# A change to a kernel

A Trainium2 kernel in raw Bass. Each change is traced through the code before it is run; then its result is given, and at the end why.

## The inputs

The reference program's inputs, by name, type and shape:

~~~text
x: float32 [32, 56, 128]
ctx_1024: float32 [32, 1500, 128]
fside_1x16xSxS2_0: float32 [1, 16, 56, 1500]
g_xattn: float32 [2]
g_ffn: float32 [2]
L0_xattn_w_out: float32 [128, 128]
L0_ffn_router_w: float32 [128, 8]
L0_ffn_router_b: float32 [8]
L0_ffn_W1: float32 [8, 128, 64]
L0_ffn_b1: float32 [8, 64]
L0_ffn_W2: float32 [8, 64, 128]
L0_ffn_b2: float32 [8, 128]
L1_xattn_scale_factor: float32 []
L1_ffn_W_router: float32 [128, 8]
L1_ffn_b_router: float32 [8]
L1_ffn_W1: float32 [8, 128, 512]
L1_ffn_b1: float32 [8, 512]
L1_ffn_W2: float32 [8, 512, 128]
L1_ffn_b2: float32 [8, 128]
~~~

## The kernel

This version passes the check below. Parts that the changes do not touch are left out, as marked.

~~~python
from contextlib import ExitStack
import concourse.bass as bass
from concourse import mybir
ACT = mybir.ActivationFunctionType
ALU = mybir.AluOpType
AX = mybir.AxisListType
F32 = mybir.dt.float32
F16 = mybir.dt.float16
P = 128
B, S, D, S2 = 32, 56, 128, 1500
H = 16
HD = D // H
T = B * S
ROWS = H * S
TILES = ROWS // P
KP = 125
KC = S2 // KP
TH = 3
KT = S2 // TH
CT = KC // TH
KE = KP + 1
KTE = CT * KE
GH = 4
NG = H // GH
GR = GH * S
GD = GH * HD
TERMS = 3
STACKED = 16 * TERMS * NG
ST = TERMS * GD
# ... lines 30 to 40 left out
def pieces(t):
    out, r = [], t * P
    while r < (t + 1) * P:
        g = r // GR
        n = min((g + 1) * GR, (t + 1) * P) - r
        at = r - t * P
        if n < P:
            n = 64 if n >= 64 and at % 64 == 0 else 32
        out.append((g, r, n))
        r += n
    return out
def flamingo(nc, x, ctx_, bias, g_xattn, g_ffn, w_out, r_w0, r_b0, w1_0, b1_0, w2_0, b2_0, scale1,
             r_w1, r_b1, w1_1, b1_1, w2_1, b2_1, ident, ident16, diag4, diag4h, row_q, row_head,
             sel0, sel1, mean_w, rank, out):
    with ExitStack() as stack:
        def sb(name, shape, dt=F32):
            return stack.enter_context(nc.sbuf_tensor(name, shape, dt))
        def sem(name):
            return stack.enter_context(nc.semaphore(name))
        resid = sb("resid", [P, T])
        normed = sb("normed", [P, T])
        bias_sb = sb("bias_sb", [P, TILES, S2])
# ... lines 63 to 68 stand in the diff
        qst = sb("qst", [P, NG, T], F16)
        qbd = sb("qbd", [P, 2, ROWS], F16)
        h16 = k16[:, :, :].rearrange("p a n -> p (a n)")[:, 0:T]
        l16 = kT16[:, :, :].rearrange("p a n -> p (a n)")[:, 0:T]
        mx = sb("mx", [P, 2, TH])
        negmax = sb("negmax", [P, 2])
        rowsum = sb("rowsum", [P, 2, TILES])
        rs16 = sb("rs16", [P, 2, TILES], F16)
        rsel = sb("rsel", [P, 2, TILES, S], F16)
        o_mask = sb("o_mask", [P, GH, S])
        o_sum = sb("o_sum", [P, S])
        r_inv = sb("r_inv", [P, S])
        comb = sb("comb", [P, S])
        wout_sb = sb("wout_sb", [P, D])
        id_sb = sb("id_sb", [P, P])
        id16_sb = sb("id16_sb", [P, P], F16)
        diag4_sb = sb("diag4_sb", [P, GH])
        diag4h_sb = sb("diag4h_sb", [P, GH], F16)
        rowq_sb = sb("rowq_sb", [P, TILES, S], F16)
        rowhead_sb = sb("rowhead_sb", [P, TILES, P], F16)
        sel0_sb = sb("sel0_sb", [E, E // 2, P])
        sel1_sb = sb("sel1_sb", [E, E, P])
        mean_sb = sb("mean_sb", [P, P])
# ... lines 92 to 99 left out
        w20_sb = sb("w20_sb", [P, E // 2, D])
# ... lines 101 to 105 left out
        b2_sb = sb("b2_sb", [E, 2, D])
        bias_flat = bias_sb[:, :, :].rearrange("p a n -> p (a n)")
        w11_sb = bias_flat[:, 0:E * F1].rearrange("p (e f) -> p e f", e=E)
        w21_sb = bias_flat[:, E * F1:2 * E * F1].rearrange("p (e k d) -> p e k d", e=E, k=F1 // P)
        rt = [sb(f"rt{i}", [P, TT, E]) for i in range(4)]
        rm = sb("rm", [P, 4, TT])
        wT = sb("wT", [E, T])
        sq = ptT[:, 0:T]
        rstd = ptT[:, T:2 * T]
        mix = ptT[:, 2 * T:2 * T + 12 * TQ].rearrange("p (s n) -> p s n", n=TQ)
        k2T = ptT[:, 0:4 * S2].rearrange("p (r u n) -> p r u n", r=2, u=2)
        p2T = ptT[:, 4 * S2:4 * S2 + KC * P].rearrange("p (c n) -> p c n", n=P)
        kst_f = kst[:, :, :].rearrange("p a n -> p (a n)").bitcast(F32)
        kv2 = [[kv[:, 0, :], kv[:, 1, :]], [kst_f[:, 0:KC * D], kst_f[:, KC * D:2 * KC * D]]]
        q2 = sb("q2", [P, 2, 2, HALF])
        o2 = sb("o2", [P, D])
        r2 = sb("r2", [P, 1])
        xin = sc[:, :, :].rearrange("p a n -> p (a n)")[:, 0:T].rearrange("p (i d) -> p i d", d=D)
        ps_s = stack.enter_context(nc.psum_tensor("ps_s", [P, TH, BANK], F32))
        ps_t = stack.enter_context(nc.psum_tensor("ps_t", [P, TH, BANK], F32))
        ps_o = stack.enter_context(nc.psum_tensor("ps_o", [P, BANK], F32))
        ps_m = stack.enter_context(nc.psum_tensor("ps_m", [P, BANK], F32))
        ps_kt = ps_m[:, :].bitcast(F16).rearrange("p (a n) -> p a n", a=2)
# ... lines 129 to 134 stand in the diff
        xT_raw = sem("xT_raw")
        xT_done = sem("xT_done")
        b1_raw = sem("b1_raw")
        b1_done = sem("b1_done")
        eps_set = sem("eps_set")
        gates_done = sem("gates_done")
        ln_mean = sem("ln_mean")
        ln_cent = sem("ln_cent")
        ln_sq = sem("ln_sq")
        ln_var = sem("ln_var")
        ln_std = sem("ln_std")
        ln_inv = sem("ln_inv")
        ln_done = sem("ln_done")
# ... lines 148 to 160 stand in the diff
        negmaxed = sem("negmaxed")
        probs = sem("probs")
        t_raw = sem("t_raw")
        t_act = sem("t_act")
# ... lines 165 to 171 stand in the diff
        projected = sem("projected")
        updated = sem("updated")
        logits = sem("logits")
        route_step = sem("route_step")
        route_exp = sem("route_exp")
        routed = sem("routed")
        wT_raw = sem("wT_raw")
        wT_done = sem("wT_done")
        hidden0 = sem("hidden0")
        spread0 = sem("spread0")
        gelu_done = sem("gelu_done")
        weighted = sem("weighted")
        y_part = sem("y_part")
        mixed0 = sem("mixed0")
        w1_in = sem("w1_in")
        hidden1 = sem("hidden1")
        hid_act = sem("hid_act")
        hid_dve = sem("hid_dve")
        spread1 = sem("spread1")
        spread_out = sem("spread_out")
        b2_sum = sem("b2_sum")
        acc_set = sem("acc_set")
        y_done = sem("y_done")
        y_mul = sem("y_mul")
        y_add = sem("y_add")
        mixed1 = sem("mixed1")
        ctx2_in = [[sem(f"ctx2_in{r}{u}") for u in range(2)] for r in range(2)]
        q2_zero = sem("q2_zero")
        q2_done = sem("q2_done")
        t2_raw = sem("t2_raw")
        e2_act = sem("e2_act")
        e2_dve = sem("e2_dve")
        scored2 = sem("scored2")
        negmax2 = sem("negmax2")
        probs2 = sem("probs2")
        pv2 = sem("pv2")
        inv2 = sem("inv2")
        normal2 = sem("normal2")
        o2_raw = sem("o2_raw")
        updated2 = sem("updated2")
# ... lines 212 to 220 stand in the diff
            (sel0_sb[:, :, :], sel0), (sel1_sb[:, :, :], sel1), (rank_sb[:, :], rank),
            (rw_sb[:, 0, :], r_w0), (rw_sb[:, 1, :], r_w1),
            (rb_sb[:, 0, :], r_b0.partition_broadcast(P)), (rb_sb[:, 1, :], r_b1.partition_broadcast(P)),
            (w10_sb[:, :, :], w1_0.rearrange("e d f -> d e f")),
            (w20_sb[:, :, :], w2_0.rearrange("(i e) f d -> (e f) i d", e=2)),
            (b1_rows[0:E // 2, :], b1_0.rearrange("(i e) f -> i (e f)", e=2)),
            (b1_rows[E // 2:B1R, :], b1_1.rearrange("e (k p) -> (e k) p", p=P)),
            (b2_sb[:, 0, :], b2_0), (b2_sb[:, 1, :], b2_1),
        ]
# ... lines 230 to 237 stand in the diff
        def var_bank(c):
            return (ps_o if c % 2 else ps_m)[:, 0:TQ]
        def norm_tensor(pe, r):
            sem_in, n_in = NORM_IN[r]
            pe.wait_ge(sem_in, n_in)
            def mean(c):
                if c >= 2:
                    pe.wait_ge(ln_cent, NQ * r + c - 1)
                pe.matmul(ps_t[:, c % 2, 0:TQ], mean_sb[:, :], resid[:, chunk(c)], start=True, stop=True).then_inc(ln_mean, 1)
            def variance(c):
                pe.wait_ge(ln_sq, NQ * r + c + 1)
                if c >= 2:
                    pe.wait_ge(ln_std, NQ * r + c - 1)
                pe.matmul(var_bank(c), mean_sb[:, :], sq[:, chunk(c)], start=True, stop=True).then_inc(ln_var, 1)
            mean(0)
            for c in range(NQ):
                if c + 1 < NQ:
                    mean(c + 1)
                variance(c)
        def norm_scalar(act, r):
            for c in range(NQ):
                act.wait_ge(ln_cent, NQ * r + c + 1)
                act.activation(sq[:, chunk(c)], normed[:, chunk(c)], ACT.Square).then_inc(ln_sq, 1)
# ... lines 261 to 264 left out
        def norm_vector(dve, r):
            for c in range(NQ):
                dve.wait_ge(ln_mean, NQ * r + c + 1)
                dve.tensor_tensor(normed[:, chunk(c)], resid[:, chunk(c)], ps_t[:, c % 2, 0:TQ], ALU.subtract).then_inc(ln_cent, 1)
            for c in range(NQ):
# ... lines 270 to 272 left out
                dve.tensor_tensor(normed[:, chunk(c)], normed[:, chunk(c)], rstd[:, chunk(c)], ALU.mult).then_inc(ln_done, 1)
# ... lines 274 to 276 left out
        def route_tensor(pe, layer):
            pe.wait_ge(ln_done, NQ * (2 * layer + 2))
            for i in range(TT):
                last = pe.matmul(ps_o[:, E * i:E * (i + 1)], normed[:, P * i:P * (i + 1)], rw_sb[:, layer, :], start=True, stop=True)
            last.then_inc(logits, 1)
            pe.wait_ge(routed, layer + 1)
            for i in range(TT):
                last = pe.transpose(four_tiles(i)[0:E, :], rt[2][:, i, :], id_sb[:, :])
# ... lines 285 to 288 left out
        def route_vector(dve, layer):
# ... lines 290 to 296 left out
            def one_hot(dst, src, top):
                link(dve.tensor_reduce(rm[:, top, :], src[:, :, :], axis=AX.X, op=ALU.max))
                link(dve.tensor_tensor(dst[:, :, :], src[:, :, :], per_token(rm[:, top, :]), ALU.is_equal))
                link(dve.tensor_tensor(dst[:, :, :], dst[:, :, :], rank_sb[:, :].unsqueeze(1).broadcast_to([P, TT, E]), ALU.mult))
                link(dve.tensor_reduce(rm[:, 1, :], dst[:, :, :], axis=AX.X, op=ALU.max))
                link(dve.tensor_tensor(dst[:, :, :], dst[:, :, :], per_token(rm[:, 1, :]), ALU.is_equal))
# ... lines 303 to 309 left out
            link(dve.tensor_tensor(rm[:, 2, :], rm[:, 2, :], rm[:, 0, :], ALU.subtract))
# ... lines 311 to 327 left out
        def mixture0_tensor(pe):
# ... lines 329 to 338 left out
            for k in range(NQ * PAIRS):
# ... lines 340 to 342 left out
                pe.matmul(ps_s[:, k % 2, 0:TQ], w10_sb[:, 2 * i:2 * i + 2, :].rearrange("p e f -> p (e f)"),
                          normed[:, chunk(c)], start=True, stop=True).then_inc(hidden0, 1)
# ... lines 345 to 370 left out
        NP2 = B // 2
        def pairs(eng, pair):
            pair(0, 0, 0)
            with eng.Fori(0, (NP2 - 2) // 2) as i:
# ... lines 375 to 381 left out
        def turned_before(p):
            return 0 if isinstance(p, int) and p == 0 else 9 * p - 3
        def second_attention_sync(sp):
            def load(p, r):
                for u in range(2):
                    sp.dma_start(kv2[r][u][0:KP, :].rearrange("p (c d) -> p c d", d=D),
                                 ctx_v[bass.ds(2 * p + u, 1), :, :, :].rearrange("a p c d -> p (a c) d")).then_inc(ctx2_in[r][u], 16)
            sp.wait_ge(attended, B)
            load(0, 0)
            for dst, src in ((w11_sb, w1_1.rearrange("e d f -> d e f")),
                             (w21_sb, w2_1.rearrange("e (k p) d -> p e k d", p=P))):
                sp.dma_start(dst, src).then_inc(w1_in, 16)
            def pair(p, r, k, last=False):
                if not last:
                    if not isinstance(p, int) or p > 0:
                        sp.wait_ge(pv2, p)
                        sp.sem_inc(passed, 1)
                    load(p + 1, 1 - r)
            pairs(sp, pair)
            for c in range(NQ):
                n = min(4, TT - 4 * c)
                sp.wait_ge(out_sb, c + 1)
                sp.dma_start(out.rearrange("b s d -> (b s) d")[4 * P * c:4 * P * c + P * n, :].rearrange("(i p) d -> p i d", p=P),
                             xin[:, 4 * c:4 * c + n, :]).then_inc(stored, 16)
            sp.wait_ge(stored, 16 * NQ)
        def second_attention_pool(pool):
# ... lines 408 to 410 left out
            def queries(p, r):
                pool.tensor_tensor(q2[:, r, :, 0:S], normed[:, bass.ds(2 * S * p, 2 * S)].rearrange("p (u q) -> p u q", u=2),
                                   scale_sb[:, 0:1].unsqueeze(2).broadcast_to([P, 2, S]), ALU.mult).then_inc(q2_done, 1)
            queries(0, 0)
            def pair(p, r, k, last=False):
                if not last:
                    if not isinstance(p, int) or p > 0:
                        pool.wait_ge(scored2, p)
                    queries(p + 1, 1 - r)
            pairs(pool, pair)
        def second_attention_scalar(act):
            def keys_out(p, r):
                for u in range(2):
                    for j in range(2):
                        act.wait_ge(t2_raw, turned_before(p) + TH * u + j + 1)
                        act.activation(k2T[:, r, u, KT * j:KT * (j + 1)], ps_t[:, j, 0:KT], ACT.Copy).then_inc(e2_act, 1)
            act.wait_ge(ln_done, NQ * 3)
            keys_out(0, 0)
            def pair(p, r, k, last=False):
# ... lines 430 to 432 left out
                if not last:
                    keys_out(p + 1, 1 - r)
                for q in range(2):
                    act.wait_ge(t2_raw, 9 * p + (6 if last else 12) + q + 1)
                    act.activation(p2T[0:KP, CT * q:CT * (q + 1), :], ps_t[0:KP, q, :].rearrange("p (c n) -> p c n", n=P),
                                   ACT.Copy).then_inc(e2_act, 1)
            pairs(act, pair)
        def second_attention_vector(dve):
            def keys_out(p, r):
                for u in range(2):
                    dve.wait_ge(t2_raw, turned_before(p) + TH * u + TH)
                    dve.tensor_copy(k2T[:, r, u, 2 * KT:3 * KT], ps_t[:, 2, 0:KT]).then_inc(e2_dve, 1)
# ... lines 445 to 449 left out
            keys_out(0, 0)
            def pair(p, r, k, last=False):
                dve.wait_ge(scored2, p + 1)
                dve.tensor_reduce(negmax[:, 0:1], ps_s[:, :, 0:KT], axis=AX.XY, op=ALU.max, negate=True).then_inc(negmax2, 1)
                if not isinstance(p, int) or p > 0:
                    update(p - 1)
                if not last:
                    keys_out(p + 1, 1 - r)
                dve.wait_ge(t2_raw, 9 * p + (9 if last else 15))
                dve.tensor_copy(p2T[0:KP, 2 * CT:3 * CT, :], ps_t[0:KP, 2, :].rearrange("p (c n) -> p c n", n=P)).then_inc(e2_dve, 1)
# ... lines 460 to 463 left out
                if not isinstance(p, int) or p > 0:
                    dve.wait_ge(o2_raw, p)
                dve.tensor_scalar(o2[:, :], ps_o[:, 0:D], r2[:, 0:1], None, ALU.mult).then_inc(normal2, 1)
            pairs(dve, pair)
            update(NP2 - 1)
        def second_attention_tensor(pe):
            def keys(p, r, k):
                for u in range(2):
                    pe.wait_ge(ctx2_in[r][u], 16 * (k + 1))
                    for j in range(TH):
                        if not isinstance(p, int) or p > 0:
                            if j < 2:
                                pe.wait_ge(e2_act, act_before(p - 1) - 2 + 2 * u + j + 1)
                            else:
                                pe.wait_ge(e2_dve, dve_before(p - 1) + u)
                        elif u == 1:
                            if j < 2:
                                pe.wait_ge(e2_act, j + 1)
                            else:
                                pe.wait_ge(e2_dve, 1)
                        for c in range(CT):
                            cc = CT * j + c
                            last = pe.transpose(ps_t[:, j, KP * c:KP * (c + 1)], kv2[r][u][0:KP, D * cc:D * (cc + 1)], id_sb[0:KP, 0:KP])
                        last.then_inc(t2_raw, 1)
            def turn_output(p):
                pe.wait_ge(normal2, p + 1)
                pe.transpose(ps_m[:, 0:P], o2[:, :], id_sb[:, :]).then_inc(o2_raw, 1)
            keys(0, 0, 0)
            def pair(p, r, k, last=False):
                pe.wait_ge(q2_done, p + 1)
                pe.wait_ge(e2_act, act_before(p) - (2 if not isinstance(p, int) or p > 0 else 0))
                pe.wait_ge(e2_dve, dve_before(p))
                if not isinstance(p, int) or p > 0:
# ... lines 497 to 502 left out
                if not isinstance(p, int) or p > 0:
                    turn_output(p - 1)
                if not last:
                    keys(p + 1, 1 - r, k + r)
                pe.wait_ge(probs2, p + 1)
                for q in range(TH):
# ... lines 509 to 512 left out
                    for c in range(CT):
                        cc = CT * q + c
                        last_mm = pe.transpose(ps_t[0:KP, q, P * c:P * (c + 1)], sc[:, r, KP * cc:KP * (cc + 1)], id_sb[:, :])
# ... lines 516 to 518 left out
                if not isinstance(p, int) or p > 0:
                    pe.wait_ge(normal2, p)
                for c in range(KC):
                    for u in range(2):
                        last_mm = pe.matmul(ps_o[HALF * u:HALF * (u + 1), 0:D], p2T[0:KP, c, HALF * u:HALF * (u + 1)],
                                            kv2[r][u][0:KP, D * c:D * (c + 1)], start=c == 0, stop=c == KC - 1)
# ... lines 525 to 528 left out
        def chunks(eng, body):
            body(0, first=True)
            with eng.Fori(1, NQ) as c:
# ... lines 532 to 538 left out
        def mixture1_tensor(pe):
# ... lines 540 to 542 left out
            def output(k, e, f):
                if f == 0 and (not isinstance(k, int) or k >= 2):
# ... lines 545 to 549 left out
            def body(c, first=False):
                for e in range(E):
                    k = E * c + e
                    start = first and e == 0
                    for f in range(FK):
                        if not start:
                            pe.wait_ge(hid_dve if f % 2 else hid_act, FK // 2 * (k - 1) + f // 2 + 1)
                        pe.matmul(hidden_bank(f), w11_sb[:, e, P * f:P * (f + 1)], normed[:, tokens(c)], start=True, stop=True).then_inc(hidden1, 1)
                        if not start:
                            output(k - 1, (e - 1) % E, f)
                    if not start:
                        pe.wait_ge(spread_out, k)
                        pe.sem_inc(passed, 1)
                    pe.matmul(ps_t[:, 1, 0:TQ], sel1_sb[:, e, :], wT[:, tokens(c)], start=True, stop=True).then_inc(spread1, 1)
                    if e == 0:
                        if not first:
                            pe.wait_ge(acc_set, c)
                            pe.sem_inc(passed, 1)
# ... lines 568 to 572 left out
            for i in range(TT):
                last = pe.transpose(four_tiles(i), resid[:, P * i:P * (i + 1)], id_sb[:, :])
                if i % 4 == 3 or i == TT - 1:
                    last.then_inc(out_raw, 1)
        def mixture1_scalar(act):
            route_scalar(act, 1)
            def body(c, first=False):
                for e in range(E):
                    k = E * c + e
                    for f in range(0, FK, 2):
                        act.wait_ge(hidden1, FK * k + f + 1)
                        if not isinstance(k, int) or k >= 2:
# ... lines 585 to 587 left out
                    if not isinstance(k, int) or k >= 2:
# ... lines 589 to 591 left out
        def mixture1_vector(dve):
            route_vector(dve, 1)
            prod, total = mix[:, 2 * FK + 2, :], mix[:, 2 * FK + 3, :]
            def weigh(k, e):
                dve.wait_ge(y_done, k + 1)
                dve.wait_ge(spread_out, k + 1)
                if not isinstance(k, int) or k >= 1:
# ... lines 599 to 606 left out
            def body(c, first=False):
                for e in range(E):
                    k = E * c + e
                    for f in range(1, FK, 2):
                        dve.wait_ge(hidden1, FK * k + f + 1)
                        if not isinstance(k, int) or k >= 2:
# ... lines 613 to 615 left out
                    if not (first and e == 0):
                        weigh(k - 1, (e - 1) % E)
                    if e == 0:
                        if not first:
                            finish(c - 1)
                            dve.wait_ge(mixed1, c)
                        dve.wait_ge(b2_sum, c + 1)
                        dve.tensor_copy(total, ps_t[:, 2, 0:TQ]).then_inc(acc_set, 1)
                        dve.wait_ge(acc_set, c + 1)
            chunks(dve, body)
            weigh(E * NQ - 1, E - 1)
            finish(NQ - 1)
            for c in range(NQ):
                n = min(4, TT - 4 * c)
                dve.wait_ge(out_raw, c + 1)
                bank = ps_s[:, c, :] if c < TH else ps_t[:, 0, :]
                dve.tensor_copy(xin[:, 4 * c:4 * c + n, :].rearrange("p i d -> p (i d)"), bank[:, 0:P * n]).then_inc(out_sb, 1)
        block = stack.enter_context(nc.Block())
        def batches(eng, batch):
            batch(0, 0, first=True)
            with eng.Fori(0, (B - 2) // 2) as i:
                batch(2 * i + 1, 1)
                batch(2 * i + 2, 0)
# ... lines 639 to 679 stand in the diff
            pool.wait_ge(consts_in, CONSTS)
            pool.wait_ge(ln_done, NQ)
            pool.wait_ge(q_high, 1)
# ... lines 683 to 690 stand in the diff
                for g in range(NG):
                    dst = qbd[0:ST, u, GR * g:GR * (g + 1)].rearrange("p (h q) -> p h q", h=GH)
                    q = qst[0:ST, g, bass.ds(S * b, S)].unsqueeze(1).broadcast_to([ST, GH, S])
                    m = diag4h_sb[0:ST, :].unsqueeze(2).broadcast_to([ST, GH, S])
                    done = pool.tensor_tensor(dst, q, m, ALU.mult)
                done.then_inc(q_ready, 1)
            def row_sums(b, u, first=False):
                pool.wait_ge(probs, TILES * (b + 1))
                if not first:
                    pool.wait_ge(attended, b)
                pool.sem_inc(passed, 1)
                pool.tensor_copy(rs16[:, 0, :], rowsum[:, u, :]).then_inc(rs_part, 1)
                pool.wait_ge(rs_part, 2 * b + 1)
                pool.tensor_tensor(rs16[:, 1, :], rowsum[:, u, :], rs16[:, 0, :], ALU.subtract).then_inc(rs_part, 1)
                pool.wait_ge(rs_part, 2 * b + 2)
                for half in range(2):
                    r = rs16[:, half, :].unsqueeze(2).broadcast_to([P, TILES, S])
                    done = pool.tensor_tensor(rsel[:, half, :, :], rowq_sb[:, :, :], r, ALU.mult)
                done.then_inc(rsel_done, 1)
            for j in range(TH):
                low(0, 0, j, first=True)
            pool.wait_ge(qst_in, STACKED)
# ... lines 713 to 721 stand in the diff
        @block.scalar
        def _(act):
            act.wait_ge(consts_in, CONSTS)
            act.activation(gates[:, :], gates_in[:, :], ACT.Tanh).then_inc(gates_done, 1)
            norm_scalar(act, 0)
            act.wait_ge(ln_done, NQ)
            act.activation(h16, normed[:, :], ACT.Copy).then_inc(q_high, 1)
            def evacuate(b, n, t):
                for q in range(2):
                    act.wait_ge(t_raw, TH * n + q + 1)
                    dst = ptT[0:KP, :].rearrange("p (c r) -> p c r", r=ROWS)
                    act.activation(dst[:, CT * q:CT * (q + 1), P * t:P * (t + 1)],
                                   ps_t[0:KP, q, :].rearrange("p (c r) -> p c r", r=P), ACT.Copy).then_inc(t_act, 1)
            def exponent(n, s, t, u):
                act.wait_ge(negmaxed, n + 1)
                act.activation(sc[:, s, :], sc[:, s, :], ACT.Exp, bias=negmax[:, s:s + 1],
                               accum_out=rowsum[:, u, t:t + 1]).then_inc(probs, 1)
            def batch(b, u, first=False, last=False):
                for t in range(TILES):
                    n = TILES * b + t
                    if not (first and t == 0):
                        evacuate(b, n - 1, (t - 1) % TILES)
                    if t == TILES - 1 and not (first or last):
                        act.wait_ge(rsel_done, b)
                    exponent(n, (u + t) % 2, t, u)
            batches(act, batch)
            evacuate(B - 1, TILES * B - 1, TILES - 1)
            norm_scalar(act, 1)
            mixture0_scalar(act)
            norm_scalar(act, 2)
            second_attention_scalar(act)
            norm_scalar(act, 3)
            mixture1_scalar(act)
        @block.vector
        def _(dve):
            dve.memset(eps_sb[:, :], EPS).then_inc(eps_set, 1)
            for c in range(NQ):
                n = min(4, TT - 4 * c)
                dve.wait_ge(xT_raw, c + 1)
                src = (ps_s[:, c, :] if c < TH else ps_t[:, 0, :])[:, 0:P * n]
                dve.tensor_copy(resid[:, 4 * P * c:4 * P * c + P * n], src).then_inc(xT_done, 1)
            dve.wait_ge(b1_raw, 1)
# ... lines 764 to 778 stand in the diff
                    dve.wait_ge(scored, TH * n + j + 1)
                    if j == 0 and (not isinstance(n, int) or n >= 2):
                        dve.wait_ge(t_raw, TH * (n - 1))
                    dve.sem_inc(passed, 1)
                    dve.tensor_tensor_reduce(
                        out=sc[:, s, KT * j:KT * (j + 1)], in0=ps_s[:, j, 0:KT], in1=bias_sb[:, t, KT * j:KT * (j + 1)],
                        scale=SCALE0, scalar=-3.0e38, op0=ALU.add, op1=ALU.max,
                        accum_out=mx[:, s, j:j + 1]).then_inc(biased, 1)
                dve.wait_ge(biased, TH * (n + 1))
                dve.tensor_reduce(negmax[:, s:s + 1], mx[:, s, :], axis=AX.X, op=ALU.max,
                                  negate=True).then_inc(negmaxed, 1)
            def evacuate(n, t):
                dve.wait_ge(t_raw, TH * (n + 1))
                dst = ptT[0:KP, :].rearrange("p (c r) -> p c r", r=ROWS)
                dve.tensor_copy(dst[:, 2 * CT:3 * CT, P * t:P * (t + 1)],
                                ps_t[0:KP, 2, :].rearrange("p (c r) -> p c r", r=P)).then_inc(t_dve, 1)
            def combine(b):
                dve.wait_ge(attended, b + 1)
                m = diag4_sb[:, :].unsqueeze(2).broadcast_to([P, GH, S])
                dve.tensor_tensor(o_mask[:, :, :], pv_acc.rearrange("p (h q) -> p h q", h=GH), m, ALU.mult).then_inc(comb_step, 1)
                dve.reciprocal(r_inv[:, :], r_acc).then_inc(comb_step, 1)
                dve.wait_ge(comb_step, 3 * b + 1)
                dve.tensor_reduce(o_sum[:, :], o_mask[:, :, :].rearrange("p h q -> p q h"), axis=AX.X, op=ALU.add
                                  ).then_inc(comb_step, 1)
                dve.wait_ge(comb_step, 3 * b + 3)
                dve.tensor_tensor(comb[:, :], o_sum[:, :], r_inv[:, :], ALU.mult).then_inc(combined, 1)
            def update(b):
                dve.wait_ge(projected, b + 1)
                r = resid[:, bass.ds(S * b, S)]
                dve.scalar_tensor_tensor(out=r, in0=ps_m[:, 0:S], scalar=gates[:, 0:1], in1=r,
                                         op0=ALU.mult, op1=ALU.add).then_inc(updated, 1)
            dve.wait_ge(qst_in, STACKED)
            dve.memset(k16[96:P, :, :], 0.0).then_inc(k_zero, 1)
            dve.wait_ge(k_zero, 1)
            for j in range(TH):
                high(0, 0, j)
            for j in range(TH):
                keys_out(0, j)
            dve.wait_ge(bias_in, 16)
            dve.wait_ge(gates_done, 1)
            def batch(b, u, first=False, last=False):
                for t in range(TILES):
                    n = TILES * b + t
                    bias_max(n, (u + t) % 2, t)
                    if not (first and t == 0):
# ... lines 824 to 835 stand in the diff
            update(B - 1)
            norm_vector(dve, 1)
            mixture0_vector(dve)
            norm_vector(dve, 2)
            second_attention_vector(dve)
            norm_vector(dve, 3)
# ... lines 842 to 848 stand in the diff
                dst = (ps_s[:, c, :] if c < TH else ps_t[:, 0, :])[:, P * (i % 4):P * (i % 4 + 1)]
# ... lines 850 to 855 stand in the diff
            def keys(b, j):
                pe.wait_ge(k_low, TH * b + j + 1)
                if isinstance(b, int) and b == 0:
                    if j > 0:
# ... lines 860 to 867 stand in the diff
                        last = pe.transpose(ps_kt[:, half, KE * c:KE * (c + 1)],
                                            k16[0:KE, half, D * cc:D * (cc + 1)], id16_sb[0:KE, 0:KE])
                last.then_inc(kt_raw, 1)
            def scores(b, u, n, t):
                for j in range(TH):
# ... lines 873 to 879 stand in the diff
                        at = r - P * t
                        stack_ = kst[0:ST, u, KTE * (TH * g + j):KTE * (TH * g + j + 1)].rearrange("p (c k) -> p c k", k=KE)
                        last = pe.matmul(ps_s[at:at + m, j, 0:KT], qbd[0:ST, u, r:r + m], stack_[:, :, 0:KP],
                                         start=True, stop=True)
                    last.then_inc(scored, 1)
            def transposes(n, s):
                pe.wait_ge(probs, n + 1)
                for q in range(TH):
                    if not isinstance(n, int) or n > 0:
                        if q < 2:
                            pe.wait_ge(t_act, 2 * (n - 1) + q + 1)
                        else:
                            pe.wait_ge(t_dve, n)
                    for c in range(CT):
                        cc = CT * q + c
                        last = pe.transpose(ps_t[0:KP, q, P * c:P * (c + 1)], sc[:, s, KP * cc:KP * (cc + 1)], id_sb[:, :])
                    last.then_inc(t_raw, 1)
# ... lines 897 to 909 stand in the diff
                        last = pe.matmul(r_acc, rowhead_sb[:, t, :], rsel[:, half, t, :],
                                         start=t == 0 and half == 0, stop=t == TILES - 1 and half == 1)
                last.then_inc(attended, 1)
# ... lines 913 to 919 stand in the diff
            scores(0, 0, 0, 0)
            def batch(b, u, first=False, last=False):
                for t in range(TILES):
                    n = TILES * b + t
                    if t < TILES - 1:
                        scores(b, u, n + 1, t + 1)
                    elif not last:
                        scores(b + 1, 1 - u, n + 1, 0)
# ... lines 928 to 937 stand in the diff
            norm_tensor(pe, 1)
            mixture0_tensor(pe)
            norm_tensor(pe, 2)
            second_attention_tensor(pe)
            norm_tensor(pe, 3)
            mixture1_tensor(pe)
_INS = ["x", "ctx_1024", "fside_1x16xSxS2_0", "g_xattn", "g_ffn", "L0_xattn_w_out", "L0_ffn_router_w",
        "L0_ffn_router_b", "L0_ffn_W1", "L0_ffn_b1", "L0_ffn_W2", "L0_ffn_b2", "L1_xattn_scale_factor",
        "L1_ffn_W_router", "L1_ffn_b_router", "L1_ffn_W1", "L1_ffn_b1", "L1_ffn_W2", "L1_ffn_b2"]
def _constants():
    import numpy as np
    row = np.arange(ROWS).reshape(TILES, P).T
    part = np.arange(P)
    one = {
        "ident": np.eye(P, dtype=np.float32),
        "ident16": np.eye(P, dtype=np.float16),
        "diag4": (part[:, None] % GD // HD == np.arange(GH)).astype(np.float32),
        "diag4h": (part[:ST, None] % GD // HD == np.arange(GH)).astype(np.float16),
        "row_q": (row[:, :, None] % S == np.arange(S)).astype(np.float16),
        "row_head": (row[:, :, None] // S == part // HD).astype(np.float16),
        "sel0": (np.arange(E)[:, None, None] == 2 * np.arange(E // 2)[:, None] + part // F0).astype(np.float32),
        "sel1": np.broadcast_to(np.eye(E, dtype=np.float32)[:, :, None], (E, E, P)).copy(),
        "mean_w": np.full((P, P), 1.0 / D, np.float32),
# ... lines 961 to 963 left out
def kernel(**inputs):
# ... lines 965 to 979 left out
    args.append(nc.dram_tensor("out_dram", (B, S, D), _mybir.dt.float32, kind="ExternalOutput").ap())
# ... lines 981 to 983 left out
~~~

## The check

Each version is built for the chip and then run in the instruction-level simulator with its race detector on. The run must end, and the outputs must be finite and agree with the reference within bounds. A version can fail by a data race, a semaphore race, a deadlock, NaN or inf, wrong values, a read of memory that it has not written, or a refusal by the build. The simulator fills memory that was never written with NaN and refuses most reads of bytes that still belong to an earlier tile.

## Change 1, to the kernel above

~~~diff
--- before.py
+++ after.py
@@ -63,6 +63,7 @@
         ptT = sb("ptT", [P, KC * ROWS])
         sc = sb("sc", [P, 2, S2])
         kv = sb("kv", [P, 2, KC * D])
+        kraw = normed[:, 0:KC * D]
         k16 = sb("k16", [P, 2, KC * D], F16)
         kT16 = sb("kT16", [P, 2, KC * KE], F16)
         kst = sb("kst", [P, 2, NG * KC * KE], F16)
@@ -129,6 +130,7 @@
         pv_acc = ps_o[:, 0:GR]
         r_acc = ps_o[:, 256:256 + S]
         passed = sem("passed")
+        early_in = sem("early_in")
         consts_in = sem("consts_in")
         x_in = sem("x_in")
         bias_in = sem("bias_in")
@@ -148,13 +150,15 @@
         q_high = sem("q_high")
         q_low = sem("q_low")
         qst_in = sem("qst_in")
-        ctx_in = [sem(f"ctx_in{j}") for j in range(TH)]
+        kraw_in = [sem(f"kraw_in{j}") for j in range(TH)]
+        k0_in = [sem(f"k0_in{j}") for j in range(TH)]
+        v_in = sem("v_in")
         k_zero = sem("k_zero")
         k_high = sem("k_high")
         k_low = sem("k_low")
         kt_raw = sem("kt_raw")
         kt_done = sem("kt_done")
-        kst_in = [sem(f"kst_in{j}") for j in range(TH)]
+        kst_in = sem("kst_in")
         q_ready = sem("q_ready")
         scored = sem("scored")
         biased = sem("biased")
@@ -165,7 +169,7 @@
         t_dve = sem("t_dve")
         rs_part = sem("rs_part")
         rsel_done = sem("rsel_done")
-        pv_part = sem("pv_part")
+        values_used = sem("values_used")
         attended = sem("attended")
         comb_step = sem("comb_step")
         combined = sem("combined")
@@ -212,9 +216,9 @@
         out_raw = sem("out_raw")
         out_sb = sem("out_sb")
         stored = sem("stored")
+        early = [(id_sb[:, :], ident), (mean_sb[:, :], mean_w)]
         consts = [
-            (id_sb[:, :], ident), (id16_sb[:, :], ident16), (mean_sb[:, :], mean_w),
-            (diag4_sb[:, :], diag4), (diag4h_sb[0:ST, :], diag4h), (rowq_sb[:, :, :], row_q),
+            (id16_sb[:, :], ident16), (diag4_sb[:, :], diag4), (diag4h_sb[0:ST, :], diag4h), (rowq_sb[:, :, :], row_q),
             (rowhead_sb[:, :, :], row_head), (wout_sb[:, :], w_out),
             (gates_in[:, 0:2], g_xattn.partition_broadcast(P)), (gates_in[:, 2:4], g_ffn.partition_broadcast(P)),
             (scale_sb[:, :], scale1.partition_broadcast(P)),
@@ -230,8 +234,11 @@
         CONSTS = 16 * len(consts)
         ctx_v = ctx_.rearrange("b (c p) d -> b p c d", p=KP)
         bias_v = bias.rearrange("a h q k -> (a h q) k").rearrange("(t p) k -> p t k", p=P)
-        def kv_third(u, j):
-            return kv[0:KP, u, CT * D * j:CT * D * (j + 1)]
+        def third(j):
+            return slice(CT * D * j, CT * D * (j + 1))
+        def raw_keys(b, j):
+            src = kv[:, 0, :] if isinstance(b, int) and b == 0 else kraw
+            return src[0:KP, third(j)]
         NORM_IN = [(xT_done, NQ), (updated, B), (mixed0, NQ), (updated2, B // 2)]
         def chunk(c):
             return slice(TQ * c, TQ * (c + 1))
@@ -639,41 +646,64 @@
             batch(B - 1, 1, last=True)
         @block.sync
         def _(sp):
-            sp.dma_start(xin, x.rearrange("b s d -> (b s) d").rearrange("(i p) d -> p i d", p=P)).then_inc(x_in, 16)
-            for dst, src in consts:
-                sp.dma_start(dst, src).then_inc(consts_in, 16)
-            def load_ctx(b, u, j):
-                sp.dma_start(kv_third(u, j).rearrange("p (c d) -> p c d", d=D),
+            def load_keys(b, j):
+                ready = k0_in[j] if isinstance(b, int) and b == 0 else kraw_in[j]
+                sp.dma_start(raw_keys(b, j).rearrange("p (c d) -> p c d", d=D),
                              ctx_v[bass.ds(b, 1), :, CT * j:CT * (j + 1), :].rearrange("a p c d -> p (a c) d")
-                             ).then_inc(ctx_in[j], 16)
-            def stack_keys(b, u, j, first=False):
-                sp.wait_ge(kt_done, TH * b + j + 1)
-                if not first:
-                    sp.sem_inc(passed, 1)
+                             ).then_inc(ready, 16)
+            def copy_values(b, u):
+                for j in range(TH):
+                    sp.wait_ge(kraw_in[j], 16 * b)
+                    if not isinstance(b, int):
+                        sp.sem_inc(passed, 1)
+                sp.dma_start(kv[0:KP, u, :], kraw[0:KP, :]).then_inc(v_in, 16)
+            def stack_keys(b, u):
+                sp.wait_ge(kt_done, TH * (b + 1))
+                if not isinstance(b, int) or b > 1:
+                    if not isinstance(b, int):
+                        sp.sem_inc(passed, 1)
                     sp.wait_ge(scored, TH * TILES * (b - 1))
                 for term, half in enumerate((0, 0, 1)):
                     for g in range(NG):
-                        sp.dma_start(kst[GD * term:GD * (term + 1), u, KTE * (TH * g + j):KTE * (TH * g + j + 1)],
-                                     kT16[GD * g:GD * (g + 1), half, KTE * j:KTE * (j + 1)]).then_inc(kst_in[j], 16)
+                        sp.dma_start(kst[GD * term:GD * (term + 1), u, KTE * TH * g:KTE * TH * (g + 1)],
+                                     kT16[GD * g:GD * (g + 1), half, :]).then_inc(kst_in, 16)
+            for dst, src in early:
+                sp.dma_start(dst, src).then_inc(early_in, 16)
+            sp.dma_start(xin, x.rearrange("b s d -> (b s) d").rearrange("(i p) d -> p i d", p=P)).then_inc(x_in, 16)
             for j in range(TH):
-                load_ctx(0, 0, j)
+                load_keys(0, j)
+            for dst, src in consts:
+                sp.dma_start(dst, src).then_inc(consts_in, 16)
             sp.dma_start(bias_sb[:, :, :], bias_v).then_inc(bias_in, 16)
             for term, (half, ready) in enumerate(((h16, q_high), (l16, q_low), (h16, q_high))):
                 sp.wait_ge(ready, 1)
                 for g in range(NG):
                     sp.dma_start(qst[GD * term:GD * (term + 1), g, :], half[GD * g:GD * (g + 1), :]).then_inc(qst_in, 16)
             for j in range(TH):
-                stack_keys(0, 0, j, first=True)
-            def batch(b, u, first=False, last=False):
-                if not last:
+                load_keys(1, j)
+            stack_keys(0, 0)
+            def batch(b, u):
+                if not isinstance(b, int) or b > 0:
+                    sp.wait_ge(values_used, b)
+                    if not isinstance(b, int):
+                        sp.sem_inc(passed, 1)
+                copy_values(b + 1, 1 - u)
+                if not isinstance(b, int) or b < B - 2:
+                    sp.wait_ge(v_in, 16 * (b + 1))
+                    if not isinstance(b, int):
+                        sp.sem_inc(passed, 1)
+                    sp.wait_ge(k_low, TH * (b + 2))
+                    if not isinstance(b, int):
+                        sp.sem_inc(passed, 1)
                     for j in range(TH):
-                        if not first:
-                            sp.wait_ge(pv_part, TH * (b - 1) + j + 1)
-                            sp.sem_inc(passed, 1)
-                        load_ctx(b + 1, 1 - u, j)
-                    for j in range(TH):
-                        stack_keys(b + 1, 1 - u, j, first=first)
-            batches(sp, batch)
+                        load_keys(b + 2, j)
+                stack_keys(b + 1, 1 - u)
+            batch(0, 0)
+            with sp.Fori(0, (B - 4) // 2) as i:
+                batch(2 * i + 1, 1)
+                batch(2 * i + 2, 0)
+            batch(B - 3, 1)
+            batch(B - 2, 0)
             second_attention_sync(sp)
         @block.gpsimd
         def _(pool):
@@ -683,8 +713,8 @@
             pool.tensor_tensor(l16, normed[:, :], h16, ALU.subtract).then_inc(q_low, 1)
             def low(b, u, j, first=False):
                 pool.wait_ge(k_high, TH * b + j + 1)
-                s = slice(CT * D * j, CT * D * (j + 1))
-                pool.tensor_tensor(k16[0:KP, 1, s], kv_third(u, j), k16[0:KP, 0, s], ALU.subtract).then_inc(k_low, 1)
+                s = third(j)
+                pool.tensor_tensor(k16[0:KP, 1, s], raw_keys(b, j), k16[0:KP, 0, s], ALU.subtract).then_inc(k_low, 1)
             def queries(b, u, first=False):
                 if not first:
                     pool.wait_ge(scored, TH * TILES * (b - 1))
@@ -713,9 +743,9 @@
             queries(0, 0, first=True)
             def batch(b, u, first=False, last=False):
                 if not last:
-                    queries(b + 1, 1 - u, first=first)
                     for j in range(TH):
                         low(b + 1, 1 - u, j)
+                    queries(b + 1, 1 - u, first=first)
                 row_sums(b, u, first=first)
             batches(pool, batch)
             second_attention_pool(pool)
@@ -764,15 +794,17 @@
             dve.tensor_copy(b1T[:, :], ps_o[:, 0:B1R]).then_inc(b1_done, 1)
             norm_vector(dve, 0)
             def high(b, u, j):
-                dve.wait_ge(ctx_in[j], 16 * (b + 1))
+                if isinstance(b, int) and b == 0:
+                    dve.wait_ge(k0_in[j], 16)
+                else:
+                    dve.wait_ge(kraw_in[j], 16 * b)
                 if not isinstance(b, int) or b > 0:
                     dve.wait_ge(kt_raw, TH * (b - 1) + j + 1)
-                s = slice(CT * D * j, CT * D * (j + 1))
-                dve.tensor_copy(k16[0:KP, 0, s], kv_third(u, j)).then_inc(k_high, 1)
+                dve.tensor_copy(k16[0:KP, 0, third(j)], raw_keys(b, j)).then_inc(k_high, 1)
             def keys_out(b, j):
                 dve.wait_ge(kt_raw, TH * b + j + 1)
                 if not isinstance(b, int) or b > 0:
-                    dve.wait_ge(kst_in[j], STACKED * b)
+                    dve.wait_ge(kst_in, STACKED * b)
                 dve.tensor_copy(kT16[:, :, KTE * j:KTE * (j + 1)], ps_kt[:, :, 0:KTE]).then_inc(kt_done, 1)
             def bias_max(n, s, t):
                 for j in range(TH):
@@ -824,12 +856,13 @@
                         evacuate(n - 1, (t - 1) % TILES)
                     if not first and t == 1:
                         combine(b - 1)
-                    if not first and t == 2:
+                    if not first and t == 5:
                         update(b - 1)
-                    if not last and 2 <= t <= 4:
-                        high(b + 1, 1 - u, t - 2)
-                    if not last and 3 <= t <= 5:
-                        keys_out(b + 1, t - 3)
+                    if not last and t == 0:
+                        for j in range(TH):
+                            high(b + 1, 1 - u, j)
+                    if not last and 1 <= t <= 3:
+                        keys_out(b + 1, t - 1)
             batches(dve, batch)
             evacuate(TILES * B - 1, TILES - 1)
             combine(B - 1)
@@ -842,7 +875,7 @@
             mixture1_vector(dve)
         @block.tensor
         def _(pe):
-            pe.wait_ge(consts_in, CONSTS)
+            pe.wait_ge(early_in, 32)
             pe.wait_ge(x_in, 16)
             for i in range(TT):
                 c = i // 4
@@ -850,6 +883,7 @@
                 last = pe.transpose(dst, xin[:, i, :], id_sb[:, :])
                 if i % 4 == 3 or i == TT - 1:
                     last.then_inc(xT_raw, 1)
+            pe.wait_ge(consts_in, CONSTS)
             pe.transpose(ps_o[:, 0:B1R], b1_rows[:, :], id_sb[0:B1R, 0:B1R]).then_inc(b1_raw, 1)
             pe.wait_ge(b1_done, 1)
             norm_tensor(pe, 0)
@@ -860,8 +894,6 @@
                         pe.wait_ge(kt_done, j)
                 else:
                     pe.wait_ge(kt_done, TH * b + j)
-                if j == 0 and (not isinstance(b, int) or b > 1):
-                    pe.wait_ge(updated, b - 1)
                 for half in range(2):
                     for c in range(CT):
                         cc = CT * j + c
@@ -873,7 +905,7 @@
                     if t == 0:
                         if j == 0:
                             pe.wait_ge(q_ready, b + 1)
-                        pe.wait_ge(kst_in[j], STACKED * (b + 1))
+                            pe.wait_ge(kst_in, STACKED * (b + 1))
                     if not isinstance(n, int) or n > 0:
                         pe.wait_ge(biased, TH * (n - 1) + j + 1)
                     for g, r, m in pieces(t):
@@ -897,13 +929,14 @@
             def attend(b, u):
                 pe.wait_ge(t_act, 2 * TILES * (b + 1))
                 pe.wait_ge(t_dve, TILES * (b + 1))
+                if not isinstance(b, int) or b > 0:
+                    pe.wait_ge(v_in, 16 * b)
                 for c in range(KC):
                     for g in range(NG):
                         last = pe.matmul(ps_o[GD * g:GD * (g + 1), 0:GR], kv[0:KP, u, D * c + GD * g:D * c + GD * (g + 1)],
                                          ptT[0:KP, ROWS * c + GR * g:ROWS * c + GR * (g + 1)],
                                          start=c == 0, stop=c == KC - 1)
-                    if c % CT == CT - 1:
-                        last.then_inc(pv_part, 1)
+                last.then_inc(values_used, 1)
                 pe.wait_ge(rsel_done, b + 1)
                 for t in range(TILES):
                     for half in range(2):
@@ -913,7 +946,7 @@
             def project(b):
                 pe.wait_ge(combined, b + 1)
                 if not isinstance(b, int) or b < B - 1:
-                    pe.wait_ge(kt_done, TH * (b + 2))
+                    pe.wait_ge(kt_done, TH * (b + 3) if not isinstance(b, int) or b < B - 2 else TH * B)
                 pe.matmul(ps_m[:, 0:S], wout_sb[:, :], comb[:, :], start=True, stop=True).then_inc(projected, 1)
             for j in range(TH):
                 keys(0, j)
@@ -928,10 +961,10 @@
                     if t == 0 and not first:
                         attend(b - 1, 1 - u)
                     transposes(n, (u + t) % 2)
-                    if t == 2 and not first:
+                    if not last and 1 <= t <= 3:
+                        keys(b + 1, t - 1)
+                    if t == 4 and not first:
                         project(b - 1)
-                    if not last and 3 <= t <= 5:
-                        keys(b + 1, t - 3)
             batches(pe, batch)
             attend(B - 1, 1)
             project(B - 1)
~~~

### Trace

**Step 1. Hunks in order.**
- `kraw = normed[:, 0:KC * D]`: an alias of `normed`, columns 0 to 1535 of T=1792.
- Semaphores: `early_in`, `kraw_in[3]`, `k0_in[3]`, `v_in`, `values_used` are new; `kst_in` becomes one; `ctx_in`, `pv_part` go.
- `early` takes `ident` and `mean_w` out of `consts`.
- `third`, `raw_keys` replace `kv_third`: batch 0 reads `kv[:, 0]`, later ones `kraw`.
- Sync: `load_keys` to `kraw`, `copy_values` to `kv[:, u]`, whole-batch `stack_keys`, loop re-split.
- Pool: `low` uses `raw_keys` and goes before `queries`.
- Vector: `high` moves to t=0, `keys_out` to t=1..3, `update` to t=5.
- Tensor: early start; `keys` loses its `updated` wait; `kst_in` is waited once; `attend` gains `v_in`; `project` moves to t=4 with a new count; `keys` moves to t=1..3.

**Step 2. Startup constants.** What reads a constant before `consts_in`? The x transposes use `id_sb`, covered by `pe.wait_ge(early_in, 32)` (two DMAs of 16). The `b1_rows` transpose follows `pe.wait_ge(consts_in, CONSTS)`. Vector reaches constants only after `b1_raw`, which follows that wait; scalar and pool keep their own. `CONSTS` uses `len(consts)`, so the count follows the move. Covered.

**Step 3. First write into `kraw`.** Could `load_keys(1, j)` overwrite live `normed`? Its readers are `h16` (`q_high`) and `l16` (`q_low`). Sync waits on both in the qst loop before it issues `load_keys(1, j)`. The Square reads precede `ln_done`, which scalar awaited before `h16`. Only partitions 0..124 are written and only those are read. The waits on `q_high` and `q_low` order it.

**Step 4. Reuse of `kraw`.** Sync batch(0): `kraw_in[j]`≥16, copy 1 to `kv[:, 1]`, `v_in`≥16, `k_low`≥6, then load 2. Readers of load 1 are the copy (`v_in`), `high(1)`, and `low(1)`, which waits `k_high`; `k_low`=6 means lows 0 and 1 are done. Middle b=15: copy 16 needs `kraw_in`≥256 (loads 1..16); `v_in`≥256; `k_low`≥51; load 17. Batch 29 loads 31. Batch 30 copies 31 (`kraw_in`≥496) and skips the load by `b < B - 2`. The loop runs b=1..28, then 29 with u=1 and 30 with u=0, so parity agrees. Only one load per third and one copy are ever in flight, which respects the Trainium skill's warning (DMA: Bandwidth & Descriptors) that two in-flight DMAs on one semaphore can fill each other's count. The next use of `normed`, `norm_vector(dve, 1)`, comes after `attend(31)` waited `v_in`≥496.

**Step 5. `kv` slots.** Does copy b+1 land on values still being read? It takes the slot of b-1 and waits `values_used`≥b, which `attend(b-1)` increments on its last value matmul. For b=1, copy 2 overwrites `kv[:, 0]`: `attend(0)` is done, and `high(0)`/`low(0)` are earlier through `k_low`. `attend(b)` waits `v_in`≥16b; in the loop's first trip the expression equals 0 and passes, right because batch 0's values came by `k0_in`, awaited by vector before any score. The slots are protected both ways.

**Step 6. One `kst_in`.** Each `stack_keys` issues 3·4=12 DMAs, 192 = STACKED. Widths: KTE·TH=1512=KC·KE on both sides, and the layout KTE·(TH·g+j) is retained. Can two batches' increments mix? `stack_keys(b+1)` needs `kt_done`≥3(b+2), and each `keys_out(b+1, j)` first waits `kst_in`≥192(b+1), so the previous group is complete. That same wait protects `kT16`. The overwritten `kst` slot held b-1, released by `scored`≥21b; batch 1's slot is fresh. The tensor engine's single wait at t=0, j=0 covers all three j because the group is whole.

**Step 7. The removed `updated` wait.** `ps_kt` is a view of `ps_m`; `project` writes `ps_m[:, 0:S]` and `update` reads it on vector. May `keys(b+1, 0)`, at batch b t=1, write while `update(b-2)` still reads? `update(b-2)` runs in vector's batch b-1 at t=5. `high(b+1)` follows it on vector at batch b t=0, increments `k_high`, pool's `low` then gives `k_low`≥3(b+1)+1, and `keys` waits for that. The Trainium skill (VectorE) says the vector engine's next op does not start until its pipe empties, and the TensorE page calls that queue strict FIFO; so the PSUM read is over before `high` raises `k_high`. That page's warning, that DRAIN is no data-visibility fence for a same-engine read-after-write, does not concern this write-after-read. The chain replaces the removed wait.

**Step 8. `project` against `keys`.** `project(b-1)` at batch b t=4 must find all `keys(b+1)` evacuated: `TH * (b + 3)` with b-1 gives 3(b+2). For b=30 it is 96; for `project(30)`, the `TH * B` arm gives 96; `project(31)` waits only `combined` as before. The next `keys` is step 7. `comb` is rewritten by `combine(b)` only after `update(b-1)` waited `projected`. Counts are exact.

**Step 9. Is there a cycle?** Batch b, t=0: the tensor engine runs `attend(b-1)`, needing vector's last evacuation; vector does `evacuate` before `high`. `high(b+1)` needs load b+1, issued in sync's batch b-1 after `attend(b-2)` and `k_low`≥3(b+1), all in batch b-1. t=1: `keys(b+1, 0)` needs pool's `low`; pool is free after `row_sums(b-1)`, whose inputs precede it. `keys_out` follows the tensor engine's `keys` of the same t, which needs only earlier vector work. t=4 `project` needs `keys_out` of t=3; t=5 `update` needs it. `stack_keys(b+1)` completes on t=3 work, before `scores(b+1, 0)` at t=6. `queries(b+1)` behind `low` is also ready by t=6. Batch 0 has load 1 issued before `stack_keys(0)`. The graph is acyclic.

**Step 10. `k16` and pool.** `high(b+1, j)` waits `kt_raw`≥3b+j+1, incremented after both halves are transposed, so both `high` and the dependent `low` may overwrite. Rows 125 up stay zero from `k_zero`. All operands are SBUF for pool, legal by the Trainium skill's PSUM rule.

**Step 11. Three dynamic waits in `attend`.** `t_act`, `t_dve` and `v_in` precede one matmul without `sem_inc`. `scores` in the earlier code already holds `q_ready`, `kst_in[0]` and `biased` together on the same engine, so the form is accepted there. Sync's loop waits are separated by `passed`.

**Step 12. Weighing.** No fault was found. The riskiest access is `keys(b+1, 0)` writing `ps_m` without `updated`; `pe.wait_ge(k_low, TH * b + j + 1)` closes it through vector's order. A small doubt remains over how the detector credits that in-order chain. The forecast is a pass.

Verdict before the run: it passes the check (chance of passing: 85 in 100).

### Result

The version passed the check.

## Why change 1 passed

A near version failed with a semaphore race:

~~~text
SemaphoreRace: DVE (I-1359) waits for semaphore $121 kraw_in0 >= 16, which can be met by SP (I-55) (incremented it to 16) and also by SP (I-96) (incremented it to 32): on hardware the wait may pass after either.
~~~

From that version to this one:

~~~diff
--- before.py
+++ after.py
@@ -152,4 +152,5 @@
         qst_in = sem("qst_in")
         kraw_in = [sem(f"kraw_in{j}") for j in range(TH)]
+        k0_in = [sem(f"k0_in{j}") for j in range(TH)]
         v_in = sem("v_in")
         k_zero = sem("k_zero")
@@ -647,10 +648,11 @@
         def _(sp):
             def load_keys(b, j):
+                ready = k0_in[j] if isinstance(b, int) and b == 0 else kraw_in[j]
                 sp.dma_start(raw_keys(b, j).rearrange("p (c d) -> p c d", d=D),
                              ctx_v[bass.ds(b, 1), :, CT * j:CT * (j + 1), :].rearrange("a p c d -> p (a c) d")
-                             ).then_inc(kraw_in[j], 16)
+                             ).then_inc(ready, 16)
             def copy_values(b, u):
                 for j in range(TH):
-                    sp.wait_ge(kraw_in[j], 16 * (b + 1))
+                    sp.wait_ge(kraw_in[j], 16 * b)
                     if not isinstance(b, int):
                         sp.sem_inc(passed, 1)
@@ -793,5 +795,8 @@
             norm_vector(dve, 0)
             def high(b, u, j):
-                dve.wait_ge(kraw_in[j], 16 * (b + 1))
+                if isinstance(b, int) and b == 0:
+                    dve.wait_ge(k0_in[j], 16)
+                else:
+                    dve.wait_ge(kraw_in[j], 16 * b)
                 if not isinstance(b, int) or b > 0:
                     dve.wait_ge(kt_raw, TH * (b - 1) + j + 1)
@@ -890,6 +895,4 @@
                 else:
                     pe.wait_ge(kt_done, TH * b + j)
-                if j == 0 and (not isinstance(b, int) or b > 2):
-                    pe.wait_ge(updated, b - 2)
                 for half in range(2):
                     for c in range(CT):
~~~

The easiest place to break is the start, where batch 0's keys and batch 1's keys are both loaded by `load_keys`. Sync issues `load_keys(0, j)`, then after `q_high` and `q_low` it issues `load_keys(1, j)`. Nothing printed makes sync wait for `high(0, 0, j)`, which vector runs only after its own `qst_in` wait.

In the near version both loads incremented `kraw_in[j]`, and the vector wait was `kraw_in[j], 16 * (b + 1)`, so 16 for batch 0. The message names this: DVE (I-1359) waits for `kraw_in0 >= 16`, which SP (I-55) meets at 16 and SP (I-96) at 32. Only `load_keys` increments `kraw_in[j]`, so in that version the counts 16 and 32 are loads 0 and 1.

Here `ready = k0_in[j] if isinstance(b, int) and b == 0 else kraw_in[j]` gives batch 0 its own semaphore, with `dve.wait_ge(k0_in[j], 16)`. The first `kraw_in` wait then belongs to load 1. Load 2 is held back by `k_low, TH * (b + 2)`, 6 at b=0, which implies `high(1)` has passed its wait, and sync waits on `kraw_in` itself before the copy.

The deciding rule comes from the message: a wait may not be satisfiable by an increment that it did not count and that is ordered neither after the wait nor after the increments it counted. The Trainium skill's DMA page gives the hardware reason: one semaphore per in-flight slot.

The trace in hindsight. The forecast was right. Steps 4 and 5 come nearest to the decisive point, but no step tests load 0 against load 1 on one semaphore. Step 4 does not show "Only one load per third and one copy are ever in flight" for loads 0 and 1 of a third: sync never waits on `k0_in`. They are safe because their semaphores and buffers differ. Step 7 is false in "next op does not start until its pipe empties": the same Trainium skill page adds that a next op that is not held starts earlier. Strict FIFO and the many vector ops between `update(b-2)` and `high(b+1)` remain. The result settles the doubt about crediting that chain in the simulator only. Recounted and correct: 192, 1512, 96, 6, 51.

To carry over. When a change adds an early load to a DMA stream, check whether a consumer's first wait can also be met by the next load, issued without waiting for that consumer or for the first load to complete; give the first load its own semaphore or order the second behind the wait or behind the first load's completion.
